# Deferred tile stores on the Pool queue, second buffers for each layer's last tile, and an earlier z product in the next-layer table

A Trainium2 kernel in raw Bass, reviewed for correctness before it was run.

## The reference

~~~python
import numpy as np
import jax
import jax.numpy as jnp
def _softmax(x, axis=-1):
    return jax.nn.softmax(x, axis=axis)
def _gelu(x):
    return jax.nn.gelu(x, approximate=True)
def _silu(x):
    return jax.nn.silu(x)
def _sigmoid(x):
    return jax.nn.sigmoid(x)
def _layernorm(x, axis=-1, eps=1e-05):
    m = jnp.mean(x, axis=axis, keepdims=True)
    v = jnp.var(x, axis=axis, keepdims=True)
    return (x - m) / jnp.sqrt(v + eps)
def _scatter_add(tgt, idx, src, axis=0):
    return tgt.at[idx].add(src)
def _segment_sum(src, seg, n):
    return jax.ops.segment_sum(src, seg, n)
kernel_name = 'mk_gnn_resnorm_d1_gnn_r32_787cc8'
def setup_inputs(seed: int=0):
    np.random.seed(seed)
    _w = jnp.asarray
    def _rec_inputs():
        import jax
        import jax.numpy as jnp
        _gk = jax.random.key(seed)
        x = -0.0004942 + 1 * jax.random.normal(jax.random.fold_in(_gk, 1), (3125, 128), jnp.float32)
        _s = jax.random.randint(jax.random.fold_in(_gk, 2), (50000,), 0, 3125, jnp.int32)
        _d = jax.random.randint(jax.random.fold_in(_gk, 3), (50000,), 0, 3125, jnp.int32)
        _loop = jnp.arange(3125, dtype=jnp.int32)
        src = jnp.concatenate([_s, _d, _loop])
        dst = jnp.concatenate([_d, _s, _loop])
        _o = jnp.argsort(dst, stable=True)
        src = src[_o]
        dst = dst[_o]
        edge_type_16 = jax.random.randint(jax.random.fold_in(_gk, 12), (103125,), 0, 16, jnp.int32)
        edge_weight = jax.random.uniform(jax.random.fold_in(_gk, 13), (103125,), jnp.float32, 0.0, 0.999998)
        return (x, src, dst, edge_type_16, edge_weight)
    x, src, dst, edge_type_16, edge_weight = _rec_inputs()
    def _L0_gnn_setup():
        import jax, jax.numpy as jnp
        import numpy as np
        N, E, D, R, H, L = (30000, 15000, 128, 16, 4, 3)
        DH = D // H
        key = jax.random.key(seed)
        ks = jax.random.split(key, 16)
        s = 1.0 / np.sqrt(D)
        return {'feat': jax.random.normal(ks[0], (N, D), jnp.float32), 'src': jax.random.randint(ks[1], (E,), 0, N, jnp.int32), 'dst': jax.random.randint(ks[2], (E,), 0, N, jnp.int32), 'etype': jax.random.randint(ks[3], (E,), 0, R, jnp.int32), 'temporal_weight': jax.random.uniform(ks[4], (E,), jnp.float32), 'W_rel': jax.random.normal(ks[5], (L, R, D, D), jnp.float32) * s, 'b_rel': jnp.zeros((L, D), jnp.float32), 'W_loop': jax.random.normal(ks[6], (L, D, D), jnp.float32) * s, 'W_gat': jax.random.normal(ks[7], (L, D, D), jnp.float32) * s, 'attn_l': jax.random.normal(ks[8], (L, H, DH), jnp.float32) * s, 'attn_r': jax.random.normal(ks[9], (L, H, DH), jnp.float32) * s, 'b_gat': jnp.zeros((L, D), jnp.float32), 'W_fuse': jax.random.normal(ks[10], (2 * D, D), jnp.float32) * (1.0 / np.sqrt(2 * D)), 'b_fuse': jnp.zeros((D,), jnp.float32), 'W_gate': jax.random.normal(ks[11], (D + 1, D), jnp.float32) * s, 'b_gate': jnp.zeros((D,), jnp.float32)}
    _L0_gnn_all = _L0_gnn_setup()
    _L0_gnn_in = {k: v for k, v in _L0_gnn_all.items() if k in ('W_rel', 'b_rel', 'W_loop', 'W_gat', 'attn_l', 'attn_r', 'b_gat', 'W_fuse', 'b_fuse', 'W_gate', 'b_gate')}
    del _L0_gnn_all
    return {'x': x, 'src': src, 'dst': dst, 'edge_type_16': edge_type_16, 'edge_weight': edge_weight, 'L0_gnn_W_rel': _L0_gnn_in['W_rel'], 'L0_gnn_b_rel': _L0_gnn_in['b_rel'], 'L0_gnn_W_loop': _L0_gnn_in['W_loop'], 'L0_gnn_W_gat': _L0_gnn_in['W_gat'], 'L0_gnn_attn_l': _L0_gnn_in['attn_l'], 'L0_gnn_attn_r': _L0_gnn_in['attn_r'], 'L0_gnn_b_gat': _L0_gnn_in['b_gat'], 'L0_gnn_W_fuse': _L0_gnn_in['W_fuse'], 'L0_gnn_b_fuse': _L0_gnn_in['b_fuse'], 'L0_gnn_W_gate': _L0_gnn_in['W_gate'], 'L0_gnn_b_gate': _L0_gnn_in['b_gate']}
def reference(x, src, dst, edge_type_16, edge_weight, L0_gnn_W_rel, L0_gnn_b_rel, L0_gnn_W_loop, L0_gnn_W_gat, L0_gnn_attn_l, L0_gnn_attn_r, L0_gnn_b_gat, L0_gnn_W_fuse, L0_gnn_b_fuse, L0_gnn_W_gate, L0_gnn_b_gate):
    import jax
    import jax.numpy as jnp
    def _L0_gnn_ref(feat, src, dst, etype, temporal_weight, W_rel, b_rel, W_loop, W_gat, attn_l, attn_r, b_gat, W_fuse, b_fuse, W_gate, b_gate):
        import jax, jax.numpy as jnp
        import numpy as np
        N, E, D, R, H, L = (30000, 15000, 128, 16, 4, 3)
        DH = D // H
        n = feat.shape[0]
        h = feat
        tw_mean = jnp.mean(temporal_weight)
        for l in range(L):
            ht = jnp.einsum('nd,rdo->nro', h, W_rel[l])
            msg = ht[src, etype]
            h_rel = jax.ops.segment_sum(msg, dst, num_segments=n)
            h_rel = h_rel + h @ W_loop[l] + b_rel[l]
            z = (h @ W_gat[l]).reshape(n, H, DH)
            el = jnp.sum(z * attn_l[l], axis=-1)
            er = jnp.sum(z * attn_r[l], axis=-1)
            e = jax.nn.leaky_relu(el[src] + er[dst], 0.2)
            m = jax.ops.segment_max(e, dst, num_segments=n)
            ex = jnp.exp(e - m[dst])
            denom = jax.ops.segment_sum(ex, dst, num_segments=n)
            alpha = ex / denom[dst]
            h_gat = jax.ops.segment_sum(alpha[:, :, None] * z[src], dst, num_segments=n)
            h_gat = h_gat.reshape(n, D) + b_gat[l]
            hc = jnp.concatenate([h_rel, h_gat], axis=1) @ W_fuse + b_fuse
            if l == 0:
                avg = jnp.full((n, 1), tw_mean, dtype=hc.dtype)
                gate = jax.nn.sigmoid(jnp.concatenate([hc, avg], axis=1) @ W_gate + b_gate)
                hc = hc * gate
            h = jax.nn.relu(hc)
        return h
    x = _layernorm(x + _L0_gnn_ref(x, src, dst, edge_type_16, edge_weight, L0_gnn_W_rel, L0_gnn_b_rel, L0_gnn_W_loop, L0_gnn_W_gat, L0_gnn_attn_l, L0_gnn_attn_r, L0_gnn_b_gat, L0_gnn_W_fuse, L0_gnn_b_fuse, L0_gnn_W_gate, L0_gnn_b_gate), axis=-1)
    return x
_drawn_inputs = setup_inputs
def setup_inputs(seed=0):
    import zlib
    import numpy as np
    out = dict(_drawn_inputs(seed))
    spreads = {'L0_gnn_b_rel': (0.0, 0.302),
     'L0_gnn_b_gat': (0.0, 0.327),
     'L0_gnn_b_fuse': (0.0, 0.1),
     'L0_gnn_b_gate': (0.0, 0.497)}
    factors = {'L0_gnn_attn_r': 2.929}
    for name, (base, spread) in spreads.items():
        noise = np.random.default_rng([zlib.crc32(name.encode()), seed]).standard_normal(out[name].shape)
        drawn = base * np.exp(spread * noise) if base else spread * noise
        out[name] = jnp.asarray(drawn.astype(out[name].dtype))
    for name, factor in factors.items():
        out[name] = (out[name] * factor).astype(out[name].dtype)
    return out
~~~

## The kernel before

This version passed the check below.

Parts that the change does not touch are left out, as marked.

~~~python
from contextlib import ExitStack
import concourse.bass as bass
from concourse import mybir
ALU = mybir.AluOpType
ACT = mybir.ActivationFunctionType
AX = mybir.AxisListType
F32 = mybir.dt.float32
BF16 = mybir.dt.bfloat16
I32 = mybir.dt.int32
U32 = mybir.dt.uint32
P = 128
PAIR = 16
BLOCK = 64
ELL = BLOCK + PAIR
NEG = -1.0e30
LEAST = -1.0e37
SLOPE = 0.2
EPS = 1e-5
def gnn_kernel(nc, x, src, dst, etype, eweight, W_rel, b_rel, W_loop, W_gat, attn_l, attn_r, b_gat,
               W_fuse, b_fuse, W_gate, b_gate, out):
    N, D = x.shape
    E = src.shape[0]
    L, R = W_rel.shape[0], W_rel.shape[1]
    H, DH = attn_l.shape[1], attn_l.shape[2]
    assert D == P and H * DH == D
    T = -(-N // P)
    NP_ = T * P
    EP = 125
    EC = E // EP
    assert EP * EC == E
    ROW = 2 * D + H
    NULL = NP_ * R
    EX = DH + 1
    M_START, M_CNT, M_ID, M_ER = 0, 1, 2, 4
    M_LOOP = M_ER + H
    M_X = M_LOOP + D
    META = M_X + D
    ZW = D + H + H + D
    HB = 25
    assert EC % (3 * HB) == 0 and T % 2 == 1
    RC = R // 4
    assert RC * D == 512
    LOWER_BY = 16 * BLOCK // 2
    LO = 64
    HI = NP_ // LO
    CLS = P
    CONSTS = 14
    ROUNDS = EC // (3 * HB)
    ER_AHEAD = T - 2 * ROUNDS
    assert ER_AHEAD == 3 and ROUNDS % 2 == 1 and T > ROUNDS + 8
    assert HI == 2 * T and T <= HB
    with ExitStack() as ctx:
        def sb(name, shape, dt=F32):
            return ctx.enter_context(nc.sbuf_tensor(name, shape, dt))
        def ps(name, shape):
            return ctx.enter_context(nc.psum_tensor(name, shape, F32))
        def sem(name):
            return ctx.enter_context(nc.semaphore(name))
        def dram(name, shape, dt=F32):
            return nc.dram_tensor(name, shape, dt).ap()
# ... lines 61 to 113 left out
        HUB = T + 1
# ... lines 115 to 126 left out
        W = (LO + HI) * HB // 2
# ... lines 128 to 146 left out
        GROUPS = dict(A=8, B=8, t8=8, t7=7)
        PIECES = dict(t4=4, t2=2, t1=1)
        GA = ("A", "B", "t8", *PIECES)
        GK = dict(GROUPS, **PIECES)
        TAIL = GA[2:]
# ... lines 152 to 155 left out
            slots[b] = room[:, used:used + GK[b] * ROW].rearrange("p (k f) -> p k f", k=GK[b])
            used += GK[b] * ROW
        for b, first in zip(PIECES, (0, 4, 6)):
            slots[b] = slots["t7"][:, first:first + GK[b]]
        assert used <= T * META and 8 * ROW <= 3 * W
        stage_head = sb("stage_head", [P, PAIR], U32)
        stage_mid = {b: sb(f"stage_mid_{b}", [P, 8], U32) for b in "AB"}
        stage_tail = {b: sb(f"stage_{b}", [P, GK[b]], U32) for b in TAIL}
        stage_hub = {b: sb(f"stage_hub_{b}", [P, GK[b]], U32) for b in GA}
        stage_id = sb("stage_id", [P, 1], U32)
        blk_start = sb("blk_start", [P, 1])
        blk_left = sb("blk_left", [P, 1])
        blk_start_u = sb("blk_start_u", [P, 1], U32)
        blk_f = sb("blk_f", [P, 2, ELL])
        er_cur = sb("er_cur", [P, 1, H])
        raw = sb("raw", [P, 9, H])
        leaky = sb("leaky", [P, 9, H])
        top = sb("top", [P, 1, H])
        peak = sb("peak", [P, 1, H])
        logit = sb("logit", [P, 9, H])
        zx = sb("zx", [P, 9, H, EX])
        acc = sb("acc", [P, H, EX])
        rden = sb("rden", [P, H, 1])
        hg = sb("hg", [P, H, DH])
        hr = sb("hr", [P, D])
        hrT = sb("hrT", [P, P])
        hgT = sb("hgT", [P, P])
        hc = sb("hc", [P, P])
        th = sb("th", [P, P])
        y = sb("y", [P, D])
        yo = sb("yo", [P, D])
        stats = sb("stats", [P, 6])
        mv = sb("mv", [P, 2])
        ve = sb("ve", [P, 1])
        nv = sb("newton", [P, 2])
        nv_i = sb("newton_i", [P, 1], I32)
        ps_rel = ps("ps_rel", [P, 512])
        ps_gat = ps("ps_gat", [P, 512])
        ps_mix = ps("ps_mix", [P, 512])
        ps_z = ps("ps_z", [P, 512])
# ... lines 196 to 295 left out
        s_out = sem("output_saved")
        def bc(ap, n):
            return ap.rearrange("p (o f) -> p o f", o=1).to_broadcast([ap.shape[0], n, ap.shape[1]])
        def bc_last(ap, n):
            return ap.rearrange("p (f o) -> p f o", o=1).to_broadcast([ap.shape[0], ap.shape[1], n])
        def counter(eng, name, value):
            reg = eng.alloc_register(name)
            eng.reg_mov(reg, value)
            return reg
        def pair_loops(eng, first, pairs, in_first, n_lowered, n_land, pair):
            with eng.If(in_first > first):
                with eng.Fori(first, in_first):
                    pair(hub=False)
            with eng.If(pairs > BLOCK // PAIR):
# ... lines 310 to 316 left out
                with eng.Fori(0, eng.snap(blocks, min_val=1, max_val=E // BLOCK)):
                    eng.wait_ge(s_lowered, n_lowered)
                    eng.reg_add(n_lowered, n_lowered, 1)
                    for b in ("A", "B"):
# ... lines 321 to 326 left out
        def load_slots(eng, t):
# ... lines 328 to 332 left out
            return n, eng.snap(pairs, min_val=1, max_val=E // PAIR), eng.snap(in_first, min_val=1, max_val=BLOCK // PAIR)
        def tail_groups(eng, n, group):
            for b, mask in (("t8", 8), ("t7", 7)):
                has = counter(eng, f"has_{nc.next_id()}", 0)
# ... lines 337 to 347 left out
        def _(sp):
            sp.dma_start(dst_i[:], dst.rearrange("(p c) -> p c", p=EP)).then_inc(s_dload, 16)
            for k, i in enumerate((0, 1, 0, 1)):
                sp.dma_start(xin[k][:], x[i * P:(i + 1) * P, :]).then_inc(s_xin[k], 16)
            sp.dma_start(wz[:, :, 0:D], W_gat.rearrange("l d o -> d l o")).then_inc(s_wload, 16)
            sp.dma_start(wz[:, :, D + 2 * H:ZW], W_loop.rearrange("l d o -> d l o")).then_inc(s_wload, 16)
            for i, a in enumerate((attn_l, attn_r)):
# ... lines 355 to 426 left out
        def _(pool):
# ... lines 428 to 445 left out
            g.memset(null_row[:, 0:2 * D], 0.0).then_inc(s_const, 1)
            g.memset(null_row[:, 2 * D:ROW], NEG).then_inc(s_const, 1)
            g.iota(meta_nat[:, :, M_ID], [[P, T]], base=0, channel_multiplier=1,
                   allow_small_or_imprecise_dtypes=True).then_inc(s_const, 1)
            g.memset(meta_nat[:, 0:T - 1, 3], 0.0).then_inc(s_const, 1)
            pool.wait_ge(s_const, CONSTS)
            pool.dma_start(table[0][NULL:NULL + 1, :], null_row[0:1, :]).then_inc(s_stored, 16)
            pool.dma_start(table[1][NULL:NULL + 1, :], null_row[0:1, :]).then_inc(s_out, 16)
            pool.dma_start(edge_rows[E:E + ELL, :].rearrange("(o c) k -> o (c k)", o=1), tail_idx[0:1, :]
                           ).then_inc(s_edge_saved, 16)
# ... lines 456 to 461 left out
            with pool.If(bad > 0):
# ... lines 463 to 473 left out
                with pool.Fori(0, EC) as c:
                    at = c * EP
                    pool.dma_start(sort_key[:], edge_cells[bass.ds(at, EP), :].bitcast(U32)).then_inc(s_sort_ld, 16)
                    pool.dma_start(sort_val[:], edge_rows_raw[bass.ds(at, EP), :]).then_inc(s_sort_ld, 16)
                    pool.dma_start(sort_keys[:], edge_cells[bass.ds(at, EP), :].bitcast(U32).rearrange("c o -> o c")
                                   .to_broadcast([EP, EP])).then_inc(s_sort_ld, 16)
# ... lines 480 to 489 left out
                    pool.indirect_dma_start(
                        out=edge_rows[:], out_offset=bass.IndirectOffsetOnAxis(ap=sort_pos[:], axis=0),
                        in_=sort_val[:], in_offset=None).then_inc(s_sort_st, 16)
                    pool.indirect_dma_start(
                        out=cursors[:], out_offset=bass.IndirectOffsetOnAxis(ap=sort_cell[:], axis=0),
# ... lines 495 to 501 left out
            for t in range(T):
                pool.indirect_dma_start(
                    out=meta_ranked[:], out_offset=bass.IndirectOffsetOnAxis(ap=rank_u[:, t:t + 1], axis=0),
                    in_=meta_nat[:, t, :], in_offset=None).then_inc(s_scatter, 16)
            pool.wait_ge(s_scatter, 16 * T)
            by_rank = meta_ranked[:].rearrange("(t p) f -> p t f", p=P)
            pool.dma_start(meta[:, :, 0:M_ER], by_rank[:, :, 0:M_ER]).then_inc(s_meta_head, 16)
            pool.dma_start(meta[:, :, M_ER:META], by_rank[:, :, M_ER:META]).then_inc(s_meta, 16)
            pool.wait_ge(s_meta_cols, 3)
            for t in range(T):
                pool.indirect_dma_start(
                    out=ell[:, t, :], out_offset=None, in_=edge_rows[:],
                    in_offset=bass.IndirectOffsetOnAxis(ap=start_u[:, t:t + 1], axis=0)).then_inc(s_ell, 16)
            pool.wait_ge(s_slots_col, 1)
            pool.dma_start(tile_slots_dram[:], tile_slots_col[:]).then_inc(s_slots_saved, 16)
# ... lines 517 to 519 left out
            pool.wait_ge(s_ell_ok, 1)
            pool.wait_ge(s_stored, 16)
            pool.wait_ge(s_out, 16)
            n_staged = counter(pool, "pool_staged", 1)
            n_blk = counter(pool, "pool_blk", 1)
# ... lines 525 to 541 left out
            def gather_hub(l, b):
                K = GK[b]
                pool.reg_add(at_now, at, 0)
                here = pool.snap(at_now, min_val=0, max_val=(HUB + 1) * ELL - K)
                g.tensor_copy(stage_hub[b][:].bitcast(I32), ell_flat[:, bass.ds(here, K)]).then_inc(s_staged, 1)
                pool.reg_add(at, at, K)
                pool.wait_ge(s_staged, n_staged)
                pool.reg_add(n_staged, n_staged, 1)
                gather(l, b, stage_hub[b])
            def next_block(t, first):
# ... lines 552 to 554 left out
                with pool.If(first):
                    g.tensor_copy(blk_start[:], meta[:, bass.ds(t, 1), M_START]).then_inc(s_blk, 1)
                    done()
                    g.tensor_copy(blk_left[:], meta[:, bass.ds(t, 1), M_CNT]).then_inc(s_blk, 1)
                    done()
                g.tensor_scalar(blk_start[:], blk_start[:], float(BLOCK), float(E), ALU.add, ALU.min
# ... lines 561 to 566 left out
                pool.indirect_dma_start(
                    out=ell[:, HUB, :], out_offset=None, in_=edge_rows[:],
                    in_offset=bass.IndirectOffsetOnAxis(ap=blk_start_u[:], axis=0)).then_inc(s_blk_ld, 16)
                pool.wait_ge(s_blk_ld, 16)
                pool.wait_ge(s_free["A"], n_free["A"])
                pool.wait_ge(s_free["B"], n_free["B"])
                pool.wait_ge(s_stored, n_stored_pool)
                pool.wait_ge(s_out, n_out_pool)
                pool.inc_swdge_sem([s_landed["A"], s_landed["B"], s_blk_ld], [LOWER_BY, LOWER_BY, 16], mode="sub")
                pool.sem_inc(s_lowered, 1)
                g.tensor_scalar(blk_f[:, 0], iota_slot[:], blk_left[:], None, ALU.is_lt).then_inc(s_blk, 1)
                done()
                g.tensor_scalar(blk_f[:, 1], ell[:, HUB, :], -float(NULL), None, ALU.add).then_inc(s_blk, 1)
                done()
                g.tensor_tensor(blk_f[:, 0], blk_f[:, 0], blk_f[:, 1], ALU.mult).then_inc(s_blk, 1)
                done()
                g.tensor_scalar(ell[:, HUB, :], blk_f[:, 0], float(NULL), None, ALU.add).then_inc(s_blk, 1)
                done()
            def store_tile(l, t):
                if l < L - 1:
                    pool.wait_ge(s_rows, n_rows_pool)
                    pool.reg_add(n_rows_pool, n_rows_pool, 1)
                else:
                    pool.wait_ge(s_yo, T if isinstance(t, int) else n_yo)
                    pool.reg_add(n_yo, n_yo, 1)
                pool.wait_ge(s_id, n_epi)
                pool.reg_add(n_epi, n_epi, 1)
                if l < L - 1:
                    pool.indirect_dma_start(
                        out=table[(l + 1) % 2][0:NP_ * R, :].rearrange("(n r) f -> n (r f)", r=R),
                        out_offset=bass.IndirectOffsetOnAxis(ap=stage_id[:], axis=0),
                        in_=rows[0][:].rearrange("p r f -> p (r f)"), in_offset=None).then_inc(s_stored, 16)
                    pool.reg_add(n_stored_pool, n_stored_pool, 16)
                else:
                    pool.indirect_dma_start(
                        out=out, out_offset=bass.IndirectOffsetOnAxis(ap=stage_id[:], axis=0),
                        in_=yo[:], in_offset=None, bounds_check=N - 1, oob_is_err=False).then_inc(s_out, 16)
                    pool.reg_add(n_out_pool, n_out_pool, 16)
            n_rows_pool = counter(pool, "pool_rows", T + 2)
            n_yo = counter(pool, "pool_yo", 1)
            def tile(l, t):
                n, pairs, in_first = load_slots(pool, t)
                pool.wait_ge(s_head, n_head)
                pool.reg_add(n_head, n_head, 1)
                free("A")
                gather(l, "A", stage_head[:, 0:8])
                free("B")
                gather(l, "B", stage_head[:, 8:16])
                with pool.If(in_first > 1):
                    with pool.Fori(1, in_first):
                        for b in ("A", "B"):
                            pool.wait_ge(s_mid[b], n_mid[b])
                            pool.reg_add(n_mid[b], n_mid[b], 1)
                            free(b)
                            gather(l, b, stage_mid[b])
                for b in ("A", "B"):
# ... lines 623 to 647 left out
            for l in range(L):
                if l == 0:
                    for k, j in ((0, 0), (0, 1), (1, 0), (1, 1)):
                        pool.wait_ge(s_saved[k][j], 16 * (T // 2 + 2 - k))
                else:
                    pool.wait_ge(s_stored, 16 * (1 + l * T))
                tile(l, 0)
                with pool.Fori(1, T) as t:
                    tile(l, t)
                    store_tile(l, t - 1)
                store_tile(l, T - 1)
            pool.wait_ge(s_out, 16 * (1 + T))
        @block.scalar
        def _(act):
            s = nc.scalar
            n_tab = counter(act, "act_tab", 1)
            n_saved = [counter(act, f"act_saved{k}", 16) for k in range(2)]
            def evacuate_chunk(k, c):
                act.wait_ge(s_chunk[c], n_tab)
                s.activation(rows[k][:, c * RC:(c + 1) * RC, 0:D],
                             ps_tab[c % 2][:].rearrange("p (r f) -> p r f", r=RC), ACT.Copy
                             ).then_inc(s_bank[(c + 2) % 4], 1)
            def evacuate_rest(k, meta_col):
                for c in range(2, 4):
                    evacuate_chunk(k, c)
                act.wait_ge(s_z_ps, n_tab)
                s.activation(rows[k][:, :, D:ROW], bc(ps_z[:, 0:D + H], R), ACT.Copy)
                s.activation(meta_col, ps_z[:, D + H:ZW].rearrange("p (o f) -> p o f", o=1), ACT.Copy
                             ).then_inc(s_rows, 1)
                act.reg_add(n_tab, n_tab, 1)
            act.sem_inc(s_bank[0], 1)
            act.sem_inc(s_bank[1], 1)
            act.sem_inc(s_rows, 1)
            act.sem_inc(s_er, 1)
            n_xT = counter(act, "act_xT", 1)
            n_er = counter(act, "act_er", 1)
            def transposed_x(k):
                act.wait_ge(s_xT_ps, n_xT)
                s.activation(hT[k][:], ps_xT[k], ACT.Copy).then_inc(s_hT[k], 1)
                act.reg_add(n_xT, n_xT, 1)
            def natural_er(t, k):
                transposed_x(k)
                act.wait_ge(s_er_ps, n_er)
                s.activation(meta_nat[:, bass.ds(t, 1), M_ER:M_X],
                             ps_gat[:, 0:H + D].rearrange("p (o f) -> p o f", o=1), ACT.Copy).then_inc(s_er, 1)
                act.reg_add(n_er, n_er, 1)
            def natural_rows(k, next_x=False):
                for j in range(2):
                    if j == 1 and next_x:
                        transposed_x(3 - k)
                    act.wait_ge(s_saved[k][j], n_saved[k])
                    for c in (2 * j, 2 * j + 1):
                        evacuate_chunk(k, c)
                    if j == 0:
                        act.wait_ge(s_z_ps, n_tab)
                    s.activation(rows[k][:, j * R // 2:(j + 1) * R // 2, D:ROW], bc(ps_z[:, 0:D + H], R // 2),
                                 ACT.Copy).then_inc((s_half, s_rows)[j], 1)
                act.reg_add(n_saved[k], n_saved[k], 16)
                act.reg_add(n_tab, n_tab, 1)
# ... lines 707 to 728 left out
            n_e = counter(act, "act_epi", 1)
            def group(K):
                act.wait_ge(s_logit, n_g)
                s.activation(zx[:, 8 - K:9, :, DH], logit[:, 8 - K:9, :], ACT.Exp).then_inc(s_wgt, 1)
# ... lines 733 to 735 left out
                s.activation(hrT[:], mix[0], ACT.Identity, bias=brel[:, l:l + 1])
                s.activation(hgT[:], mix[1], ACT.Identity, bias=bgat[:, l:l + 1]).then_inc(s_T, 1)
            def fused(l):
                if l < L - 1:
                    act.wait_ge(s_fuse, n_e)
                if l == 0:
                    s.activation(hc[:], mix[2], ACT.Identity, bias=bfuse[:]).then_inc(s_hc, 1)
                elif l < L - 1:
                    s.activation(hT[0][:], mix[2], ACT.Relu, bias=bfuse[:]).then_inc(s_hT[0], 1)
            def gate_and_half_table(l):
                if l == 0:
                    act.wait_ge(s_gate_ps, n_e0)
                    s.activation(th[:], mix[3], ACT.Tanh, bias=gate_bias[:], scale=0.5).then_inc(s_th, 1)
                    act.reg_add(n_e0, n_e0, 1)
                if l < L - 1:
                    act.wait_ge(s_stored, n_stored)
                    act.reg_add(n_stored, n_stored, 16)
                    for c in range(2):
                        evacuate_chunk(0, c)
                act.reg_add(n_e, n_e, 1)
            def rest_of_table(l, t):
                if l < L - 1:
                    evacuate_rest(0, meta[:, bass.ds(t, 1), M_ER:M_X])
            n_e0 = counter(act, "act_epi0", 1)
            n_stored = counter(act, "act_stored", 16)
            def tile(l, t, previous):
                n, pairs, _ = load_slots(act, t)
                group(8)
                if previous is not None:
                    transposed(l)
                    fused(l)
                group(8)
# ... lines 768 to 776 left out
                first = 2 if split else 1
                with act.If(pairs > first):
                    with act.Fori(first, pairs):
                        group(8)
                        group(8)
                tail_groups(act, n, lambda b: group(GK[b]))
            act.wait_ge(s_bload, 16 * (5 + 3 * L))
            act.wait_ge(s_slots, 16)
            act.wait_ge(s_gbias, 1)
            for j in range(2):
                act.wait_ge(s_saved[0][j], 16 * (T // 2 + 2))
            act.wait_ge(s_meta, 16)
            for l in range(L):
                tile(l, 0, None)
                with act.Fori(1, T) as t:
                    tile(l, t, t - 1)
                transposed(l)
                fused(l)
                gate_and_half_table(l)
                rest_of_table(l, T - 1)
        @block.tensor
        def _(pe):
            n_tab = counter(pe, "pe_tab", 1)
            def table_products(l, k, hT_count, width=ZW, mid=None, chunks=range(4)):
                if chunks[0] == 0:
                    pe.wait_ge(s_hT[k], hT_count)
                for c in chunks:
                    pe.wait_ge(s_bank[c], n_tab)
                    pe.matmul(ps_tab[c % 2][:], hT[k][:], wrel[:, l, c * RC * D:(c + 1) * RC * D],
                              start=True, stop=True).then_inc(s_chunk[c], 1)
                    if c == 0:
                        pe.wait_ge(s_rows, n_tab)
                        pe.matmul(ps_z[:, 0:width], hT[k][:], wz[:, l, 0:width], start=True, stop=True
                                  ).then_inc(s_z_ps, 1)
                    if c == 1 and mid:
                        mid()
                if chunks[-1] == 3:
                    pe.reg_add(n_tab, n_tab, 1)
            pe.wait_ge(s_const, CONSTS)
            pe.wait_ge(s_wload, 16 * 4)
            pe.wait_ge(s_wz, 1)
            n_xin = [counter(pe, f"pe_xin{k}", 16) for k in range(4)]
            n_hT = [counter(pe, f"pe_hT{k}", 1) for k in range(4)]
# ... lines 820 to 827 left out
            def natural_er(k):
# ... lines 829 to 833 left out
                pe.reg_add(n_hT[k], n_hT[k], 1)
            def natural_rows(k, next_x=False):
                transposed_x(2 + k)
                table_products(0, 2 + k, n_hT[2 + k], D + H, mid=(lambda: transpose_x(3 - k)) if next_x else None)
# ... lines 838 to 874 left out
            pe.matmul(ps_rel[:, 0:T], ident[0:LO, :], halves[:, 0], start=True, stop=False)
            pe.matmul(ps_rel[:, 0:T], shift[:], halves[:, 1], start=False, stop=True).then_inc(s_deg_nat, 1)
            pe.wait_ge(s_cls, 1)
            pe.wait_ge(s_er, T + 1)
# ... lines 879 to 904 left out
            LAST = 4
# ... lines 906 to 924 left out
            def group(b, first=False, mid=None, n_slots=None):
                K = GK[b]
                def relation_sum(b):
                    pe.wait_ge(s_landed[b], n_land[b])
                    pe.reg_add(n_land[b], n_land[b], 16 * GK[b])
                    if first:
# ... lines 931 to 942 left out
                W = H * EX
# ... lines 944 to 954 left out
            def fuse(l):
                pe.wait_ge(s_T, n_e)
                if l < L - 1:
                    pe.matmul(mix[2], wfuse[:, 0], hrT[:], start=True, stop=False)
                    pe.matmul(mix[2], wfuse[:, 1], hgT[:], start=False, stop=True).then_inc(s_fuse, 1)
                else:
                    pe.matmul(mix[2], ones[0:1, :], bfuse_row[:], start=True, stop=False)
                    pe.matmul(mix[2], hrT[:], wfuse[:, 0], start=False, stop=False)
                    pe.matmul(mix[2], hgT[:], wfuse[:, 1], start=False, stop=True).then_inc(s_fuse, 1)
            def gate(l):
                if l == 0:
                    pe.wait_ge(s_hc, n_e0)
                    pe.matmul(mix[3], wgate[:], hc[:], start=True, stop=True).then_inc(s_gate_ps, 1)
            def half_table(l):
                if l < L - 1:
                    table_products(l + 1, 0, n_hT[0], chunks=range(2))
            def rest_of_table(l):
                if l < L - 1:
                    table_products(l + 1, 0, n_hT[0], chunks=range(2, 4))
# ... lines 974 to 978 left out
            def tile(l, t, previous):
# ... lines 980 to 987 left out
                        with pe.If(in_first > 1):
                            group("A")
                    rest_of_table(l)
                    if split:
                        with pe.If(in_first > 1):
                            group("B")
                else:
                    group("A", first=True)
                    group("B")
                pair_loops(pe, 2 if split else 1, pairs, in_first, n_lowered, n_land, lambda hub: (group("A"), group("B")))
                tail_groups(pe, n, lambda b: group(b, n_slots=n))
                pe.reg_add(n_h, n_h, 1)
            for l in range(L):
                tile(l, 0, False)
                with pe.Fori(1, T) as t:
                    tile(l, t, True)
                transpose_sums(l)
                fuse(l)
                gate(l)
# ... lines 1007 to 1009 left out
        def _(dve):
# ... lines 1011 to 1033 left out
            def fold(l):
                nonlocal folded
                for i in range(2):
                    folded += 1
                    v.tensor_tensor(attn_tmp[:], wz[:, l, 0:D], attn[:, i, l], ALU.mult).then_inc(s_fold, 1)
                    dve.wait_ge(s_fold, folded)
                    r = v.tensor_reduce(wz[:, l, D + i * H:D + (i + 1) * H],
# ... lines 1041 to 1057 left out
            dve.wait_ge(s_eload, 16 * 5)
            v.scalar_tensor_tensor(src_i[:], src_i[:], float(R), typ_i[:], ALU.mult, ALU.add).then_inc(s_edge_rows, 1)
            dve.wait_ge(s_deg_nat, 1)
            step(v.tensor_copy(degree[:], ps_rel[:, 0:T]))
            step(v.tensor_scalar(cls[:], degree[:], float(CLS - 1), None, ALU.min))
            v.tensor_tensor(oh_cls, bc(cls[:], CLS), values[:, :, 0:T], ALU.is_equal).then_inc(s_cls, 1)
            v.memset(before[:, 0:1], 0.0)
            v.tensor_tensor_scan(before[:, 1:T], ones[:, 0:T - 1], degree[:, 0:T - 1], 0.0, ALU.mult, ALU.add
# ... lines 1066 to 1080 left out
            def diagonals(c):
                tiles = chunks[c]
                v.tensor_tensor(diag[c % 2][:, 0:len(tiles)], bc(ident[:], len(tiles)),
                                bc_last(cls_base[:, tiles[0]:tiles[-1] + 1], CLS), ALU.mult).then_inc(s_diag, 1)
            diagonals(0)
            diagonals(1)
# ... lines 1087 to 1103 left out
            step(v.tensor_scalar(gate_bias[:], bgate[:, 1:2], tw_mean[:], bgate[:, 0:1], ALU.mult, ALU.add))
            v.tensor_scalar(gate_bias[:], gate_bias[:], 0.5, None, ALU.mult).then_inc(s_gbias, 1)
            for l in range(1, L):
                fold(l)
# ... lines 1108 to 1137 left out
            dve.wait_ge(s_meta_head, 16)
            v.tensor_copy(start_u[:], meta[:, :, M_START]).then_inc(s_meta_cols, 1)
            v.tensor_copy(id_u[:], meta[:, :, M_ID]).then_inc(s_meta_cols, 1)
            v.tensor_copy(cnt_r[:], meta[:, :, M_CNT]).then_inc(s_meta_cols, 1)
            dve.wait_ge(s_deg_ps, 1)
            step(v.tensor_reduce(tile_slots_f[:], ps_cnt[0:T, 0:P], AX.X, ALU.max))
# ... lines 1144 to 1150 left out
            v.tensor_copy(ell[:, T], ell[:, 0]).then_inc(s_ell_ok, 1)
            v.tensor_copy(stage_head[:].bitcast(I32), ell[:, 0, 0:PAIR]).then_inc(s_head, 1)
            for b in "AB":
                v.memset(stage_mid[b][:].bitcast(I32), 0).then_inc(s_mid[b], 1)
            for b in TAIL[1:]:
                v.memset(stage_tail[b][:].bitcast(I32), 0)
            v.memset(slots["t7"], 0.0)
            v.memset(stage_tail["t8"][:].bitcast(I32), 0).then_inc(s_tail, 1)
            dve.wait_ge(s_ell_ok, 2)
            v.memset(acc[:], 0.0).then_inc(s_acc, 1)
# ... lines 1161 to 1181 left out
            def stage_mids(b):
# ... lines 1183 to 1185 left out
                dve.reg_add(mid_at, mid_at, 8)
            def stage_tails(t, n, in_first):
                dve.wait_ge(s_tail, n_tail)
                dve.reg_add(n_tail, n_tail, 1)
                for b, K in [(b, GK[b]) for b in TAIL]:
                    dve.reg_alu(piece_at, n, PAIR - 2 * K, ALU.bitwise_and)
                    dve.reg_alu(piece_at, piece_at, dve.snap(in_first * PAIR + t * ELL), ALU.add)
                    copy_indices(stage_tail[b][:], piece_at, K)
                ins = v.memset(slots["t7"][:, :, 2 * D:ROW], LEAST)
                ins.then_inc(s_tail, 1)
            def stage_next_head(t):
                dve.wait_ge(s_head, n_head)
                dve.reg_add(n_head, n_head, 1)
                v.tensor_copy(stage_head[:].bitcast(I32), ell_flat[:, bass.ds((t + 1) * ELL, PAIR)]).then_inc(s_head, 1)
            def stage_ids(l, t):
                dve.wait_ge(s_stored, n_stored)
                if l < L - 1:
                    dve.reg_add(n_stored, n_stored, 16)
                else:
                    dve.wait_ge(s_out, n_id_out)
                    dve.reg_add(n_id_out, n_id_out, 16)
                v.tensor_copy(stage_id[:].bitcast(I32), id_u[:, bass.ds(t, 1)].bitcast(I32)).then_inc(s_id, 1)
            def group(b, stage=False, n_slots=None, meanwhile=None):
                K = GK[b]
                lo = 8 - K
                def landed(b):
                    dve.wait_ge(s_landed[b], n_land[b])
                    dve.reg_add(n_land[b], n_land[b], 16 * GK[b])
                if b == "t7":
                    dve.wait_ge(s_tail, n_tail)
                    pieces(dve, n_slots, landed)
# ... lines 1217 to 1228 left out
                dve.wait_ge(s_top, n_g)
                v.scalar_tensor_tensor(peak[:], top[:], SLOPE, top[:], ALU.mult, ALU.max).then_inc(s_peak, 1)
                dve.wait_ge(s_leaky, n_g)
                v.tensor_copy(raw[:, 8:9], top[:]).then_inc(s_keep, 1)
# ... lines 1233 to 1237 left out
                v.tensor_tensor(zx[:, lo:8, :, 0:DH], slots[b][:, :, D:2 * D].rearrange("p k (h c) -> p k h c", h=H),
                                zx[:, lo:8, :, DH:EX].to_broadcast([P, K, H, DH]), ALU.mult).then_inc(s_zx, 1)
                v.tensor_tensor(acc[:], acc[:], zx[:, 8, :, DH:EX].to_broadcast([P, H, EX]), ALU.mult
                                ).then_inc(s_scaled, 1)
# ... lines 1242 to 1258 left out
                dve.wait_ge(s_rden, n_rd)
                dve.reg_add(n_rd, n_rd, 1)
                v.tensor_tensor(hg[:], acc[:, :, 0:DH], rden[:].to_broadcast([P, H, DH]), ALU.mult
                                ).then_inc(s_h2, 1)
            n_rd = counter(dve, "v_rden", 1)
            def norm_step(ins):
                ins.then_inc(s_norm, 1)
                dve.wait_ge(s_norm, n_norm)
                dve.reg_add(n_norm, n_norm, 1)
            def epilogue(l, t):
                if l == 0:
                    dve.wait_ge(s_th, n_e)
                    v.scalar_tensor_tensor(th[:], th[:], 1.0, hc[:], ALU.add, ALU.mult).then_inc(s_gated, 1)
                    dve.wait_ge(s_gated, n_e)
                    v.tensor_scalar(hT[0][:], th[:], 0.5, 0.0, ALU.mult, ALU.max).then_inc(s_hT[0], 1)
                    dve.reg_add(n_e, n_e, 1)
                elif l == L - 1:
                    for _ in range(3):
                        norm_step(v.tensor_scalar(nv[:, 1:2], nv[:, 0:1], nv[:, 0:1], ve[:], ALU.mult, ALU.mult))
                        norm_step(v.tensor_scalar(nv[:, 1:2], nv[:, 1:2], -0.5, 1.5, ALU.mult, ALU.add))
                        norm_step(v.tensor_tensor(nv[:, 0:1], nv[:, 0:1], nv[:, 1:2], ALU.mult))
                    dve.wait_ge(s_out, n_out)
                    dve.reg_add(n_out, n_out, 16)
                    v.tensor_scalar(yo[:], y[:], mv[:, 0:1], nv[:, 0:1], ALU.subtract, ALU.mult).then_inc(s_yo, 1)
            def norm_statistics(l, t):
                if l == L - 1:
                    dve.wait_ge(s_fuse, n_f)
                    dve.reg_add(n_f, n_f, 1)
                    norm_step(v.scalar_tensor_tensor(y[:], mix[2], 0.0, meta[:, bass.ds(t, 1), M_X:META]
                                                     .rearrange("p o f -> p (o f)"), ALU.max, ALU.add))
                    norm_step(v.bn_stats(stats[:], y[:]))
                    norm_step(v.bn_aggr(mv[:], stats[:]))
                    norm_step(v.tensor_scalar(ve[:], mv[:, 1:2], EPS, None, ALU.add))
# ... lines 1292 to 1299 left out
                    norm_statistics(l, previous)
            def tile(l, t, previous):
                n, pairs, in_first = load_slots(dve, t)
                start_tile(t)
                dve.reg_mov(mid_at, t * ELL + PAIR)
                group("A", stage=True, meanwhile=lambda: stage_tails(t, n, in_first))
                group("B", stage=True, meanwhile=lambda: between(l, t, previous))
                if previous is not None:
                    epilogue(l, previous)
                pair_loops(dve, 1, pairs, in_first, n_lowered, n_land, lambda hub: (group("A", not hub), group("B", not hub)))
                tail_groups(dve, n, lambda b: group(b, n_slots=n))
                end_tile(t)
            for l in range(L):
                if l:
                    dve.wait_ge(s_rows, T + 1 + l * T)
                tile(l, 0, None)
                with dve.Fori(1, T) as t:
                    tile(l, t, t - 1)
                stage_ids(l, T - 1)
                norm_statistics(l, T - 1)
                epilogue(l, T - 1)
_INS = ['x', 'src', 'dst', 'edge_type_16', 'edge_weight', 'L0_gnn_W_rel', 'L0_gnn_b_rel', 'L0_gnn_W_loop',
        'L0_gnn_W_gat', 'L0_gnn_attn_l', 'L0_gnn_attn_r', 'L0_gnn_b_gat', 'L0_gnn_W_fuse', 'L0_gnn_b_fuse',
        'L0_gnn_W_gate', 'L0_gnn_b_gate']
def kernel(**inputs):
    import numpy as _np
    import concourse.bacc as _bacc
    from concourse.bass_utils import run_bass_kernel_spmd as _run
    nc = _bacc.Bacc("TRN2", target_bir_lowering=False, num_devices=1)
    arrays, args = {}, []
    for name in _INS:
        a = _np.ascontiguousarray(inputs[name])
        arrays[f"in_{name}"] = a
        args.append(nc.dram_tensor(f"in_{name}", a.shape, mybir.dt.from_np(a.dtype), kind="ExternalInput").ap())
    out = nc.dram_tensor("out", inputs["x"].shape, F32, kind="ExternalOutput").ap()
# ... lines 1335 to 1338 left out
~~~

## The change

The store of a finished tile moves from the end of the next tile's Pool work to just after the first gather of the tile after that, so the gather queue is not held up by a table that is still being evacuated. Each layer's last tile gets its own `stage_id`, `rows` and `yo` buffer, so its epilogue need not wait for the store before it. The z product of the next-layer table is issued before the relation chunks, and its broadcast copy moves ahead of the chunk copies.

~~~diff
--- before.py
+++ after.py
@@ -161,9 +161,9 @@
         stage_head = sb("stage_head", [P, PAIR], U32)
         stage_mid = {b: sb(f"stage_mid_{b}", [P, 8], U32) for b in "AB"}
         stage_tail = {b: sb(f"stage_{b}", [P, GK[b]], U32) for b in TAIL}
         stage_hub = {b: sb(f"stage_hub_{b}", [P, GK[b]], U32) for b in GA}
-        stage_id = sb("stage_id", [P, 1], U32)
+        stage_id = [sb(f"stage_id{i}", [P, 1], U32) for i in range(2)]
         blk_start = sb("blk_start", [P, 1])
         blk_left = sb("blk_left", [P, 1])
         blk_start_u = sb("blk_start_u", [P, 1], U32)
         blk_f = sb("blk_f", [P, 2, ELL])
@@ -182,9 +182,9 @@
         hgT = sb("hgT", [P, P])
         hc = sb("hc", [P, P])
         th = sb("th", [P, P])
         y = sb("y", [P, D])
-        yo = sb("yo", [P, D])
+        yo = [sb(f"yo{i}", [P, D]) for i in range(2)]
         stats = sb("stats", [P, 6])
         mv = sb("mv", [P, 2])
         ve = sb("ve", [P, 1])
         nv = sb("newton", [P, 2])
@@ -581,27 +581,27 @@
                 g.tensor_tensor(blk_f[:, 0], blk_f[:, 0], blk_f[:, 1], ALU.mult).then_inc(s_blk, 1)
                 done()
                 g.tensor_scalar(ell[:, HUB, :], blk_f[:, 0], float(NULL), None, ALU.add).then_inc(s_blk, 1)
                 done()
-            def store_tile(l, t):
+            def store_tile(l, last):
                 if l < L - 1:
                     pool.wait_ge(s_rows, n_rows_pool)
                     pool.reg_add(n_rows_pool, n_rows_pool, 1)
                 else:
-                    pool.wait_ge(s_yo, T if isinstance(t, int) else n_yo)
+                    pool.wait_ge(s_yo, T if last else n_yo)
                     pool.reg_add(n_yo, n_yo, 1)
                 pool.wait_ge(s_id, n_epi)
                 pool.reg_add(n_epi, n_epi, 1)
                 if l < L - 1:
                     pool.indirect_dma_start(
                         out=table[(l + 1) % 2][0:NP_ * R, :].rearrange("(n r) f -> n (r f)", r=R),
-                        out_offset=bass.IndirectOffsetOnAxis(ap=stage_id[:], axis=0),
-                        in_=rows[0][:].rearrange("p r f -> p (r f)"), in_offset=None).then_inc(s_stored, 16)
+                        out_offset=bass.IndirectOffsetOnAxis(ap=stage_id[last][:], axis=0),
+                        in_=rows[last][:].rearrange("p r f -> p (r f)"), in_offset=None).then_inc(s_stored, 16)
                     pool.reg_add(n_stored_pool, n_stored_pool, 16)
                 else:
                     pool.indirect_dma_start(
-                        out=out, out_offset=bass.IndirectOffsetOnAxis(ap=stage_id[:], axis=0),
-                        in_=yo[:], in_offset=None, bounds_check=N - 1, oob_is_err=False).then_inc(s_out, 16)
+                        out=out, out_offset=bass.IndirectOffsetOnAxis(ap=stage_id[last][:], axis=0),
+                        in_=yo[last][:], in_offset=None, bounds_check=N - 1, oob_is_err=False).then_inc(s_out, 16)
                     pool.reg_add(n_out_pool, n_out_pool, 16)
             n_rows_pool = counter(pool, "pool_rows", T + 2)
             n_yo = counter(pool, "pool_yo", 1)
             def tile(l, t):
@@ -609,8 +609,11 @@
                 pool.wait_ge(s_head, n_head)
                 pool.reg_add(n_head, n_head, 1)
                 free("A")
                 gather(l, "A", stage_head[:, 0:8])
+                if not isinstance(t, int):
+                    with pool.If(t > 1):
+                        store_tile(l, last=False)
                 free("B")
                 gather(l, "B", stage_head[:, 8:16])
                 with pool.If(in_first > 1):
                     with pool.Fori(1, in_first):
@@ -653,10 +656,10 @@
                     pool.wait_ge(s_stored, 16 * (1 + l * T))
                 tile(l, 0)
                 with pool.Fori(1, T) as t:
                     tile(l, t)
-                    store_tile(l, t - 1)
-                store_tile(l, T - 1)
+                store_tile(l, last=False)
+                store_tile(l, last=True)
             pool.wait_ge(s_out, 16 * (1 + T))
         @block.scalar
         def _(act):
             s = nc.scalar
@@ -669,10 +672,8 @@
                              ).then_inc(s_bank[(c + 2) % 4], 1)
             def evacuate_rest(k, meta_col):
                 for c in range(2, 4):
                     evacuate_chunk(k, c)
-                act.wait_ge(s_z_ps, n_tab)
-                s.activation(rows[k][:, :, D:ROW], bc(ps_z[:, 0:D + H], R), ACT.Copy)
                 s.activation(meta_col, ps_z[:, D + H:ZW].rearrange("p (o f) -> p o f", o=1), ACT.Copy
                              ).then_inc(s_rows, 1)
                 act.reg_add(n_tab, n_tab, 1)
             act.sem_inc(s_bank[0], 1)
@@ -741,22 +742,25 @@
                 if l == 0:
                     s.activation(hc[:], mix[2], ACT.Identity, bias=bfuse[:]).then_inc(s_hc, 1)
                 elif l < L - 1:
                     s.activation(hT[0][:], mix[2], ACT.Relu, bias=bfuse[:]).then_inc(s_hT[0], 1)
-            def gate_and_half_table(l):
+            def gate_and_half_table(l, last=False):
                 if l == 0:
                     act.wait_ge(s_gate_ps, n_e0)
                     s.activation(th[:], mix[3], ACT.Tanh, bias=gate_bias[:], scale=0.5).then_inc(s_th, 1)
                     act.reg_add(n_e0, n_e0, 1)
                 if l < L - 1:
-                    act.wait_ge(s_stored, n_stored)
+                    if not last:
+                        act.wait_ge(s_stored, n_stored)
                     act.reg_add(n_stored, n_stored, 16)
+                    act.wait_ge(s_z_ps, n_tab)
+                    s.activation(rows[last][:, :, D:ROW], bc(ps_z[:, 0:D + H], R), ACT.Copy)
                     for c in range(2):
-                        evacuate_chunk(0, c)
+                        evacuate_chunk(last, c)
                 act.reg_add(n_e, n_e, 1)
-            def rest_of_table(l, t):
+            def rest_of_table(l, t, last=False):
                 if l < L - 1:
-                    evacuate_rest(0, meta[:, bass.ds(t, 1), M_ER:M_X])
+                    evacuate_rest(last, meta[:, bass.ds(t, 1), M_ER:M_X])
             n_e0 = counter(act, "act_epi0", 1)
             n_stored = counter(act, "act_stored", 16)
             def tile(l, t, previous):
                 n, pairs, _ = load_slots(act, t)
@@ -782,33 +786,37 @@
                 tail_groups(act, n, lambda b: group(GK[b]))
             act.wait_ge(s_bload, 16 * (5 + 3 * L))
             act.wait_ge(s_slots, 16)
             act.wait_ge(s_gbias, 1)
-            for j in range(2):
-                act.wait_ge(s_saved[0][j], 16 * (T // 2 + 2))
+            for k in range(2):
+                for j in range(2):
+                    act.wait_ge(s_saved[k][j], 16 * (T // 2 + 2 - k))
             act.wait_ge(s_meta, 16)
             for l in range(L):
                 tile(l, 0, None)
                 with act.Fori(1, T) as t:
                     tile(l, t, t - 1)
                 transposed(l)
                 fused(l)
-                gate_and_half_table(l)
-                rest_of_table(l, T - 1)
+                gate_and_half_table(l, last=True)
+                rest_of_table(l, T - 1, last=True)
         @block.tensor
         def _(pe):
             n_tab = counter(pe, "pe_tab", 1)
+            def z_product(l, k, width):
+                pe.wait_ge(s_rows, n_tab)
+                pe.matmul(ps_z[:, 0:width], hT[k][:], wz[:, l, 0:width], start=True, stop=True).then_inc(s_z_ps, 1)
             def table_products(l, k, hT_count, width=ZW, mid=None, chunks=range(4)):
                 if chunks[0] == 0:
                     pe.wait_ge(s_hT[k], hT_count)
+                    if l:
+                        z_product(l, k, width)
                 for c in chunks:
                     pe.wait_ge(s_bank[c], n_tab)
                     pe.matmul(ps_tab[c % 2][:], hT[k][:], wrel[:, l, c * RC * D:(c + 1) * RC * D],
                               start=True, stop=True).then_inc(s_chunk[c], 1)
-                    if c == 0:
-                        pe.wait_ge(s_rows, n_tab)
-                        pe.matmul(ps_z[:, 0:width], hT[k][:], wz[:, l, 0:width], start=True, stop=True
-                                  ).then_inc(s_z_ps, 1)
+                    if c == 0 and l == 0:
+                        z_product(l, k, width)
                     if c == 1 and mid:
                         mid()
                 if chunks[-1] == 3:
                     pe.reg_add(n_tab, n_tab, 1)
@@ -993,9 +1001,10 @@
                             group("B")
                 else:
                     group("A", first=True)
                     group("B")
-                pair_loops(pe, 2 if split else 1, pairs, in_first, n_lowered, n_land, lambda hub: (group("A"), group("B")))
+                pair_loops(pe, 2 if split else 1, pairs, in_first, n_lowered, n_land,
+                           lambda hub: (group("A"), group("B")))
                 tail_groups(pe, n, lambda b: group(b, n_slots=n))
                 pe.reg_add(n_h, n_h, 1)
             for l in range(L):
                 tile(l, 0, False)
@@ -1196,16 +1205,17 @@
             def stage_next_head(t):
                 dve.wait_ge(s_head, n_head)
                 dve.reg_add(n_head, n_head, 1)
                 v.tensor_copy(stage_head[:].bitcast(I32), ell_flat[:, bass.ds((t + 1) * ELL, PAIR)]).then_inc(s_head, 1)
-            def stage_ids(l, t):
-                dve.wait_ge(s_stored, n_stored)
+            def stage_ids(l, t, last=False):
+                if not last:
+                    dve.wait_ge(s_stored, n_stored)
                 if l < L - 1:
                     dve.reg_add(n_stored, n_stored, 16)
-                else:
+                elif not last:
                     dve.wait_ge(s_out, n_id_out)
                     dve.reg_add(n_id_out, n_id_out, 16)
-                v.tensor_copy(stage_id[:].bitcast(I32), id_u[:, bass.ds(t, 1)].bitcast(I32)).then_inc(s_id, 1)
+                v.tensor_copy(stage_id[last][:].bitcast(I32), id_u[:, bass.ds(t, 1)].bitcast(I32)).then_inc(s_id, 1)
             def group(b, stage=False, n_slots=None, meanwhile=None):
                 K = GK[b]
                 lo = 8 - K
                 def landed(b):
@@ -1264,9 +1274,9 @@
             def norm_step(ins):
                 ins.then_inc(s_norm, 1)
                 dve.wait_ge(s_norm, n_norm)
                 dve.reg_add(n_norm, n_norm, 1)
-            def epilogue(l, t):
+            def epilogue(l, t, last=False):
                 if l == 0:
                     dve.wait_ge(s_th, n_e)
                     v.scalar_tensor_tensor(th[:], th[:], 1.0, hc[:], ALU.add, ALU.mult).then_inc(s_gated, 1)
                     dve.wait_ge(s_gated, n_e)
@@ -1276,11 +1286,12 @@
                     for _ in range(3):
                         norm_step(v.tensor_scalar(nv[:, 1:2], nv[:, 0:1], nv[:, 0:1], ve[:], ALU.mult, ALU.mult))
                         norm_step(v.tensor_scalar(nv[:, 1:2], nv[:, 1:2], -0.5, 1.5, ALU.mult, ALU.add))
                         norm_step(v.tensor_tensor(nv[:, 0:1], nv[:, 0:1], nv[:, 1:2], ALU.mult))
-                    dve.wait_ge(s_out, n_out)
-                    dve.reg_add(n_out, n_out, 16)
-                    v.tensor_scalar(yo[:], y[:], mv[:, 0:1], nv[:, 0:1], ALU.subtract, ALU.mult).then_inc(s_yo, 1)
+                    if not last:
+                        dve.wait_ge(s_out, n_out)
+                        dve.reg_add(n_out, n_out, 16)
+                    v.tensor_scalar(yo[last][:], y[:], mv[:, 0:1], nv[:, 0:1], ALU.subtract, ALU.mult).then_inc(s_yo, 1)
             def norm_statistics(l, t):
                 if l == L - 1:
                     dve.wait_ge(s_fuse, n_f)
                     dve.reg_add(n_f, n_f, 1)
@@ -1305,20 +1316,21 @@
                 group("A", stage=True, meanwhile=lambda: stage_tails(t, n, in_first))
                 group("B", stage=True, meanwhile=lambda: between(l, t, previous))
                 if previous is not None:
                     epilogue(l, previous)
-                pair_loops(dve, 1, pairs, in_first, n_lowered, n_land, lambda hub: (group("A", not hub), group("B", not hub)))
+                pair_loops(dve, 1, pairs, in_first, n_lowered, n_land,
+                           lambda hub: (group("A", not hub), group("B", not hub)))
                 tail_groups(dve, n, lambda b: group(b, n_slots=n))
                 end_tile(t)
             for l in range(L):
                 if l:
                     dve.wait_ge(s_rows, T + 1 + l * T)
                 tile(l, 0, None)
                 with dve.Fori(1, T) as t:
                     tile(l, t, t - 1)
-                stage_ids(l, T - 1)
+                stage_ids(l, T - 1, last=True)
                 norm_statistics(l, T - 1)
-                epilogue(l, T - 1)
+                epilogue(l, T - 1, last=True)
 _INS = ['x', 'src', 'dst', 'edge_type_16', 'edge_weight', 'L0_gnn_W_rel', 'L0_gnn_b_rel', 'L0_gnn_W_loop',
         'L0_gnn_W_gat', 'L0_gnn_attn_l', 'L0_gnn_attn_r', 'L0_gnn_b_gat', 'L0_gnn_W_fuse', 'L0_gnn_b_fuse',
         'L0_gnn_W_gate', 'L0_gnn_b_gate']
 def kernel(**inputs):
~~~

## The check

The check is the build for the chip, then a run in the instruction-level simulator with its race detector on. The run must end, and the outputs must be finite and agree with the reference within bounds. The ways it can end:

A. it passes
B. a data race: two accesses to the same memory (SBUF, PSUM or DRAM) that nothing orders, a PSUM bank conflict among them
C. a semaphore race: a wait that different increments can meet, or an increment or clear that is not ordered with a wait and can change what the wait sees
D. deadlock or hang: instructions wait on each other for ever, whether the build finds the cycle, the simulator stops, or the run times out
E. NaN or inf turns up in an output or on the way
F. wrong values: finite, but they differ from the reference by more than the check allows
G. a read of memory that was never written or still holds another tile's data, or an access out of bounds
H. the build refuses the kernel: no space, an operand or instruction that the hardware rules do not allow, or a check of the builder such as low-precision accumulation
I. the chip stops the program with an error

## The review, before the run

T = 25, L = 3, R = 16, ROW = 260. Some lines are not shown; where a conclusion depends on them, this is stated.

**Store count.** In the loop, `with pool.If(t > 1)` fires for t = 2..24, giving 23 stores for tiles 0..22. The two calls after the loop store tiles 23 and 24, so each layer makes 25. `n_rows_pool`, `n_epi` and `n_yo` advance only inside `store_tile`. The call after the loop for tile 23 waits `s_yo` at `n_yo` = 24, and the last waits at T = 25. Both agree with the DVE's order.

**Deadlock.** In tile t the Pool issues gather A, then needs `s_rows` and `s_id` for tile t-2. Both are produced inside tile t-1, all of whose gathers were issued earlier. In tile t, ACT and DVE wait for store t-2 before refilling `rows[0]` and `stage_id[0]`. The Pool issues that store before `free("B")`, with no dependence on their progress in tile t. No cycle forms.

**`rows[0]`.** The z copy moved into `gate_and_half_table`, below `act.wait_ge(s_stored, n_stored)`, so it cannot overwrite a row block still being stored. The Pool reads after `s_rows`. That increment is on the last ACT instruction of the table, which follows the z copy and the chunk copies in order, as before.

**`rows[1]`.** Its earlier reader is the natural-phase save. The new ACT wait on `s_saved[k][j]` uses 16·(T//2+2-k), or 208 for k = 1, the value the Pool already waits for. At the end of layer 1 the earlier reader is layer 0's last store. ACT's counter still advances when the wait is skipped, so at layer 1's first epilogue it waits for 16·26 = 416, which covers both stores left in flight. The allocation of `rows` is hidden, so an alias cannot be fully excluded. The visible assertions bound the slot overlays by `T * META` and `3 * W`, neither of which is the size of `rows`.

**`stage_id` and `yo`.** DVE's `n_stored` also advances on the skipped wait, so the first `stage_ids` of the next layer waits for every earlier store. `yo[1]` is written once. In the last layer `stage_id[0]` and `yo[0]` keep their `s_out` waits.

**Two stores in flight on one semaphore.** Stores 23 and 24 may overlap. The danger would be a wait at an intermediate count. The waits for store 22 finish before store 23 can be issued, because `s_id` and `s_rows` or `s_yo` follow them. The next waits are for the whole layer: 16·(1+l·T), or 16·(1+T) on `s_out`. The block loader uses the number issued, `n_stored_pool`. No partial wait remains.

**DRAM overlap.** The two scatters write disjoint node ids. The `meta_ranked` loop already has T unordered scatters to one tensor in flight, and it passed. The next layer's gathers wait for the whole count.

**PSUM `ps_z`.** `z_product` waits `s_rows >= n_tab`, and for a next-layer table `s_rows` rises on the copy of the last columns of `ps_z`. ACT waits `s_z_ps` before the z copy. Its later `meta_col` copy is behind that wait in program order. The natural phase keeps its old order through `c == 0 and l == 0`. The chunk banks still alternate through `s_bank`.

**Dropped waits as hidden ordering.** For the last tile, `hT[0]` is still protected in layer 0 by PE gate → `s_gate_ps` → `s_th`, and in layer 1 by `s_fuse`. `hc` and `th` are ordered by DVE's `hg` and the fuse chain.

**Build.** `rows[True]` is a valid list index. `yo` adds 512 bytes per partition and `stage_id` four. Total SBUF use is not visible. `If` on the loop variable resembles the other conditions.

Numerics and shapes are unchanged.

The place that deserves the least trust is the last-tile path, where waits disappear and two stores share one count. The counters close it.

Chances: A 0.81, B 0.06, C 0.03, D 0.04, E 0.01, F 0.01, G 0.01, H 0.02, I 0.01.

Forecast: A.

## The result

The version passed the check.

## Why

The run ended with right values and no race reported. The counts below explain this, with T = 25 and L = 3. No variant with a part left out was run.

**Where the store now sits.** In trip t ≥ 2 the Pool issues the A gather, then the store of tile t-2, then `free("B")` and the B gather. The rows and ids of tile t-2 are made by ACT and DVE in trip t-1, and every gather of that trip is issued by then. ACT's `act.wait_ge(s_stored, n_stored)` in trip t needs that same store, which already stands before gather B in Pool order.

The guard `with pool.If(t > 1)` matters. With `t > 0`, the Pool in trip 1 would wait for `s_rows` = T + 2 before issuing gather B. ACT raises that count only after its second `group(8)`, which needs B's data. The two would then wait on each other (not run).

**Number of stores.** Trips 2 to 24 give 23 stores, and the two calls after the loop give tiles 23 and 24. That is 25 per layer, matching `n_yo`, `n_epi` and the wait `16 * (1 + T)`.

**`rows[0]` and `stage_id[0]`.** The epilogue of tile j waits for 16·(1 + j) in layer 0, that is, the null row and stores 0 to j-1. The last tile skips the wait, but both `act.reg_add(n_stored, n_stored, 16)` and DVE's add remain. Layer 1 therefore starts at 16·26 = 416. Had the adds been skipped too, ACT's and DVE's waits in layer 1 would lag by one store (not run).

**The z copy.** It moved ahead of the chunk copies but stayed below the `s_stored` wait.

**`ps_z`.** The earlier product is guarded by `pe.wait_ge(s_rows, n_tab)`. For a next-layer table `s_rows` rises on the `meta_col` copy, the last reader of `ps_z`; in the natural phase it rises on the second z copy, the last reader there. ACT reads only after `act.wait_ge(s_z_ps, n_tab)`. The `l == 0` condition keeps the natural phase in its old order.

**Second buffers.** `yo[1]` is written once. After the natural phase `rows[1]` and `stage_id[1]` are used at most once per layer, and the previous layer's store is covered by `pool.wait_ge(s_stored, 16 * (1 + l * T))`, which precedes every gather of the new layer. ACT's new wait on `s_saved[1]` guards the first use of `rows[1]`. The Pool waits on the same semaphores before layer 0's gathers, so that use appears ordered twice.

**Two stores on one semaphore.** Stores 23 and 24 may overlap. Store 23 cannot start before the waits for store 22 are met, because `s_id` and `s_rows` or `s_yo` follow them. The waits after that ask for the whole layer's sum, so no wait can be met by a mixture of the two.

The evidence does not show which of two redundant orders is needed, nor the allocation of `rows`, which is in lines left out. Any gain in speed is also not shown.

## On a chip

The run used one simulated timing, so overlap of the last two stores on real queues is not shown. The Trainium skill's DMA page says only the full count proves that data has landed, and the code waits only for full sums here. The z copy into `rows` has no increment of its own and relies on a later ACT instruction's increment, as in the earlier version; no chip run of it is shown.

## The review in hindsight

The forecast was right. The deciding steps were the count that ACT's counter still advances when the wait is skipped, so that layer 1 begins at 16·26 = 416, and the argument that no wait falls between stores 23 and 24.

The deadlock step was also worked out in the right direction: tile t-2's rows come from trip t-1, whose gathers are all issued.

One weakness is real though harmless. For `rows[1]` the review rested on ACT's waits. It named the Pool's layer-start waits but did not say that these, which precede all gathers of the layer, already order that buffer's reuse. Seeing that would have closed the last-tile path, which it trusted least, more firmly. The line on `hc` and `th` is also very short. The visible chain is that DVE runs `epilogue(l, previous)` inside the tile before producing the next `hg`.

## What to carry to other kernels

When a wait is skipped for a special trip because it has its own buffer, check that the expected count still advances by the increment that trip causes. When a store is moved later in a queue, write down which trip makes its inputs and whether any gather they need is issued after it. When several DMAs may be in flight on one semaphore, check that every wait met in that time asks for the full sum of all of them: the Trainium skill's DMA page warns that early completions of a later one can fill the count of an earlier one, and advises one semaphore per in-flight slot.
